# A change to a kernel

A Trainium2 kernel in raw Bass. Each change is traced through the code before it is run; then its result is given, and at the end why.

## The inputs

From the reference program:

~~~python
kernel_name = 'mk_conv_attn_hybrid_d2_conv_nchw256_r2_53d833'
~~~

The reference program's inputs, by name, type and shape:

~~~text
x: float32 [4, 128, 32, 32]
L0_conv_theta_w: float32 [64, 128]
L0_conv_phi_w: float32 [64, 128]
L0_conv_proj_w: float32 [128, 128]
L1_attn_Wk: float32 [128, 128]
L1_attn_bk: float32 [128]
L1_attn_Wq: float32 [128, 128]
L1_attn_bq: float32 [128]
L1_attn_Wv: float32 [128, 128]
L1_attn_bv: float32 [128]
L1_ffn_Wg: float32 [128, 8]
L1_ffn_bg: float32 [8]
L1_ffn_W1: float32 [8, 128, 512]
L1_ffn_b1: float32 [8, 512]
L1_ffn_W2: float32 [8, 512, 128]
L1_ffn_b2: float32 [8, 128]
~~~

## The kernel

This version passes the check below. Parts that the changes do not touch are left out, as marked.

~~~python
import math
from contextlib import ExitStack
import concourse.bass as bass
from concourse import mybir
F32 = mybir.dt.float32
# ... lines 6 to 11 stand in the diff
AX = mybir.AxisListType
P = 128
B = 4
S = 1024
T = S // P
TT = B * T
PAIRS = T // 2
# ... lines 19 to 22 left out
WS = 64.0
HALF = 512
VW = P + 1
CST = 128.0
RK = 0.5 ** (1.0 / 3.0)
TOP = 2.0 ** 15
E = 8
HID = 512
HC = HID // P
TR = 2 * P
CAP = TT * P + TR
CT = CAP // TR
MT = TT
FIRST = 8
SECOND = 8
THIRD = (2 * TT - E) // 2 - FIRST - SECOND
WHOLE = FIRST + SECOND + THIRD
HALVES = 2 * TT + E - 1 - 2 * WHOLE
REST = HALVES + HALVES % 2
# ... lines 42 to 47 stand in the diff
def build(nc, x, theta_w, phi_w, proj_w, Wk, bk, Wq, bq, Wv, bv, Wg, bg, W1, b1, W2, b2, out):
    ds = bass.ds
    with ExitStack() as ctx:
        def sb(name, shape, dt):
            return ctx.enter_context(nc.sbuf_tensor(name, shape, dt))
        def ps(name, shape, dt=F32):
            return ctx.enter_context(nc.psum_tensor(name, shape, dt))
        def sem(name):
            return ctx.enter_context(nc.semaphore(name))
        X = sb("X", [P, B, S], F32)
        X16 = sb("X16", [P, 2, S], F16)
# ... lines 59 to 65 stand in the diff
        VL = sb("VL", [P, 4, T, P], F16)
        EH = sb("EH", [P, 2, T, S], F16)
        EL = sb("EL", [P, 2, T, S], F16)
        E32 = sb("E32", [P, 2, S], F32)
        mx = sb("mx", [P, T], F32)
        mx16 = sb("mx16", [P, 2, PAIRS], F16)
        ident16 = sb("ident16", [P, P], F16)
        ident32 = sb("ident32", [P, P], F32)
        ones16 = sb("ones16", [P, P], F16)
        B2 = sb("B2", [P, P], F16)
        B232 = sb("B232", [P, P], F32)
        pick = sb("pick", [P, E, P], F16)
        W32 = sb("W32", [P, 5, P], F32)
        W16 = sb("W16", [P, 2, 3, 2, P], F16)
# ... lines 80 to 86 stand in the diff
        lnc = sb("lnc", [P, 2], F32)
        lnv = sb("lnv", [P, 2], F32)
# ... lines 89 to 97 left out
        WG16 = sb("WG16", [P, 2, E], F16)
# ... lines 99 to 101 left out
        topf = sb("topf", [P, 2, T], F32)
# ... lines 103 to 108 left out
        picked = sb("picked", [P, E, T], F16)
        tri = sb("tri", [P, P], F16)
# ... lines 111 to 116 left out
        posi = sb("posi", [P, 2, B * T], U32)
        gap = sb("gap", [P, B, T], F32)
# ... lines 119 to 127 stand in the diff
        half_ends = sb("half_ends", [P, MT], F32)
        iotaj = sb("iotaj", [P, max(REST, THIRD)], F32)
# ... lines 130 to 145 left out
        tabf = sb("tabf", [P, 2, WHOLE + REST], F32)
        tabi = sb("tabi", [P, 2, WHOLE + REST], I32)
        padrow = sb("padrow", [P, E], I32)
        ones16f = sb("ones16f", [P, 2 * E], F32)
        W1H = sb("W1H", [P, E * HID], F16)
        W1L = sb("W1L", [P, E * HID], F16)
        QK0 = QK[:].rearrange("p a b c -> p (a b c)")
        W2HL = QK0[:, 0:8 * S].rearrange("p (g k d) -> p g k d", g=E * HC, k=2)
# ... lines 154 to 161 stand in the diff
               for t in (EL0, QK0[:, 8 * S:]) for b in range(t.shape[1] // (2 * TR))]
        yid = sb("yid", [P, Y_BUFS, 2], U32)
        VL0 = VL[:].rearrange("p a t c -> p (a t c)")
# ... lines 165 to 171 stand in the diff
        PV = ps("PV", [P, 2, HALF])
        PR = ps("PR", [P, 2, HALF])
# ... lines 174 to 183 left out
        vecs = sem("vecs")
# ... lines 185 to 188 left out
        w1_in = sem("w1_in")
        w1_row_in = sem("w1_row_in")
        w1_zeroed = sem("w1_zeroed")
# ... lines 192 to 223 left out
        iotas = sem("iotas")
        tri_zero = sem("tri_zero")
        wexp_in = sem("wexp_in")
        wexp_scaled = sem("wexp_scaled")
# ... lines 228 to 234 left out
        scattered = [sem(f"scattered{c}") for c in range(B)]
# ... lines 236 to 242 left out
        pad_done = sem("pad_done")
        pad_static = sem("pad_static")
# ... lines 245 to 250 stand in the diff
        hl_ready = sem("hl_ready")
        y_full = sem("y_full")
# ... lines 253 to 308 left out
        def rows_half(h):
            return MX[:, h * HALF:(h + 1) * HALF].bitcast(F16)
# ... lines 311 to 331 left out
        def loads_of(j):
            return sum(16 if k < WHOLE else 16 * len(halves(k)) for k in range(j % IN_BUFS, j + 1, IN_BUFS))
        block = ctx.enter_context(nc.Block())
        @block.sync
        def _(sp):
# ... lines 337 to 341 left out
            for j, (w, bias) in enumerate(((Wq, bq), (Wk, bk), (Wv, bv))):
                sp.dma_start(W32[:, 2 + j, :], w).then_inc(b_in, 16)
                sp.dma_start(W0b[:, j, :], w[0, :].partition_broadcast(P)).then_inc(b_in, 16)
            sp.dma_start(Wg32[:], Wg).then_inc(g_in, 16)
            sp.dma_start(Wg0b[:], Wg[0, :].partition_broadcast(P)).then_inc(g_in, 16)
# ... lines 347 to 352 left out
                sp.dma_start(B232[r:r + E, :], b2).then_inc(b2_in, 16)
            def row(m, h):
# ... lines 355 to 369 stand in the diff
                    sp.dma_start(Xw.rearrange("p (e c d) -> p e c d", e=E, c=HC),
                                 W2.rearrange("e (c h) d -> h e c d", c=HC)).then_inc(wexp_in, 16)
                row(m, 0)
# ... lines 373 to 379 stand in the diff
                if m == 1:
# ... lines 381 to 399 stand in the diff
                    k = listed_at(j, q)
                    r = sp.value_load(tabi[0:1, 0, k:k + 1], min_val=0, max_val=2 * E * CT + E - 1)
                    sp.dma_start(tin[:, b, q], zbuf[ds(r * P, P), :]).then_inc(tin_full[b], 16)
# ... lines 403 to 416 left out
            sp.wait_ge(pad_static, 16 * 2 * E)
            sp.wait_ge(table_ready, 2)
            for c in range(2):
                sp.wait_ge(scattered[c], 16 * 2 * T)
            for j in range(FIRST):
                load_tile(j)
            sp.wait_ge(table_ready, 4)
            sp.wait_ge(scattered[2], 16 * 2 * T)
# ... lines 425 to 431 stand in the diff
            for j in range(FIRST + SECOND, WHOLE):
# ... lines 433 to 446 left out
        def _(pool):
            nc.gpsimd.memset(ident32[:], 0.0).then_inc(zero_ready, 1)
            pool.wait_ge(zero_ready, 1)
            nc.gpsimd.affine_select(out=ident32[:], in_=ident32[:], compare_op=ALU.not_equal, fill=1.0, base=0,
                                    pattern=[[-1, P]], channel_multiplier=1).then_inc(zero_ready, 1)
# ... lines 452 to 461 stand in the diff
            iot(iotaj[:], [[1, max(REST, THIRD)]], base=0, **kw).then_inc(iotas, 1)
            iot(ecap[:], [[CAP, E]], base=0, **kw).then_inc(iotas, 1)
            iot(ecapt[:], [[CT, E]], base=0, **kw).then_inc(iotas, 1)
            iot(ecaph[:], [[2 * CT, E]], base=0, **kw).then_inc(iotas, 1)
            iot(start[:], [[CAP, E]], base=0, **kw).then_inc(iotas, 1)
            nc.gpsimd.memset(restart[:], 1.0).then_inc(iotas, 1)
# ... lines 468 to 474 stand in the diff
            nc.gpsimd.memset(QK[0:CE, :, 1, :], 0.0).then_inc(preset, 1)
# ... lines 476 to 478 left out
            nc.gpsimd.memset(ZZ[:, :, 0:1], CST).then_inc(preset, 1)
            nc.gpsimd.memset(ZZ[:, :, P:P + 1], 0.0).then_inc(preset, 1)
# ... lines 481 to 487 left out
            def scatter(first, n):
                for k in range(first, first + n):
# ... lines 490 to 496 stand in the diff
            for s in STEPS:
# ... lines 498 to 501 left out
                def normalise(a_, i):
                    n = i + (PAIRS * a_ + 1)
                    t = ds(i * 2 + T * (a_ % B), 2)
                    k = ds(i * 2, 2)
# ... lines 506 to 512 left out
                    nc.gpsimd.tensor_tensor(ZZ[:, t, 1:P], ZC[:, :, 1:P], wide(rstd[:, a_ % 2, k], 1), ALU.mult)
                    nc.gpsimd.tensor_tensor(Z[:, :, 1:P], ZC[:, :, 1:P], wide(rstd[:, a_ % 2, k], 1), ALU.mult).then_inc(zh_ready, 1)
                def split_last(i):
                    pool.wait_ge(z_ready, i + 1)
                    t = T * (a % B) + 2 * i
                    nc.gpsimd.tensor_tensor(ZZ[:, t:t + 2, P + 1:2 * P], (Z, ZC)[i % 2][:, :, 1:P], ZZ[:, t:t + 2, 1:P],
                                            ALU.subtract).then_inc(z_split, 1)
                def split(a_, i):
                    pool.wait_ge(zh_ready, i + (PAIRS * a_ + 1))
                    t = ds(i * 2 + T * (a_ % B), 2)
                    nc.gpsimd.tensor_tensor(ZZ[:, t, P + 1:2 * P], Z[:, :, 1:P], ZZ[:, t, 1:P], ALU.subtract) \
                        .then_inc(z_split, 1)
                def e_low(w, i):
                    pool.wait_ge(sc_free, second_half(i + PAIRS * w, 1) + 2)
                    c = slice(HALF, S)
                    nc.gpsimd.tensor_tensor(EL[:, w % 2, ds(i * 2, 2), c], E32h[1], EH[:, w % 2, ds(i * 2, 2), c],
                                            ALU.subtract).then_inc(e32_free[1], 1)
                def e_low_first(i):
                    pool.wait_ge(sc_free, (2 if isinstance(i, int) and i == 0 else first_half(i, 1)) + 2)
                    c = slice(0, HALF)
                    nc.gpsimd.tensor_tensor(EL[:, 0, ds(i * 2, 2), c], E32h[0], EH[:, 0, ds(i * 2, 2), c],
# ... lines 534 to 541 left out
                    if late is not None:
                        e_low(*late)
# ... lines 544 to 552 stand in the diff
                                                ALU.subtract).then_inc(w1_augmented, 1)
                    pair(0, before)
                    if s == 2:
                        pool.wait_ge(w1_in, 32)
# ... lines 557 to 587 left out
            def put(j):
                b = j % Y_BUFS
                pool.wait_ge(y_ready, j + 1)
                for q in halves(j):
                    nc.gpsimd.indirect_dma_start(
                        out=ybuf, out_offset=bass.IndirectOffsetOnAxis(ap=yid[:, b, q:q + 1], axis=0),
                        in_=y32[b][:, q, :], in_offset=None).then_inc(y_out[b], 16)
# ... lines 595 to 597 left out
        def _(pe):
# ... lines 599 to 604 left out
            for s in STEPS:
# ... lines 606 to 616 left out
                def transposes(i):
# ... lines 618 to 621 left out
                    for h in range(2):
                        for q in range(2):
                            t = i * 2 + (T * (v % B) + q)
                            at = h * 256 + q * P
                            last = mm(o_[:, at:at + P], ZZ[:, ds(t, 1), h * P:(h + 1) * P], ident16[:], True, True)
# ... lines 627 to 629 left out
                def values(i, v=v):
# ... lines 631 to 635 left out
                    for q in range(2):
                        c = i * 256 + q * P
                        o_ = o[:, q * P:(q + 1) * P]
                        mm(o_, xh[:, ds(c, P)], W16[:, lay, 2, 0, :], True, False)
                        mm(o_, xh[:, ds(c, P)], W16[:, lay, 2, 1, :], False, False)
                        last = mm(o_, xl[:, ds(c, P)], W16[:, lay, 2, 0, :], False, True)
                    last.then_inc(pr_full[bank], 1)
                def projected(name, i, v=v):
# ... lines 644 to 647 left out
                    mm(o_, W16[:, lay, j, 0, :], xh[:, ds(i * 256, 256)], True, False)
                    mm(o_, W16[:, lay, j, 0, :], xl[:, ds(i * 256, 256)], False, False)
                    last = mm(o_, W16[:, lay, j, 1, :], xh[:, ds(i * 256, 256)], False, True)
# ... lines 651 to 900 left out
            FT = [PR[:, h, :].bitcast(F16) for h in range(2)]
            def rows_T(j):
                pe.wait_ge(tin_full[j % IN_BUFS], loads_of(j))
                if j >= 2:
                    pe.wait_ge(zt_ready, j - 1)
# ... lines 906 to 918 left out
            def hidden(j):
# ... lines 920 to 922 left out
                pe.wait_ge(zt_ready, j + 1)
                if j >= 2:
                    pe.wait_ge(hl_ready, j - 1)
                for q in (None,) if j < WHOLE else halves(j):
                    e = expert(j, q)
                    r = slice(0, TR) if q is None else slice(q * P, (q + 1) * P)
                    for c in range(HC):
                        o_ = WIDE[b][:, c * TR:(c + 1) * TR][:, r]
                        w = ds(e * HID + c * P, P)
                        mm(o_, W1H[:, w], zT[:, b, 0, r], True, False)
                        mm(o_, W1H[:, w], zT[:, b, 1, r], False, False)
                        last = mm(o_, W1L[:, w], zT[:, b, 0, r], False, True)
                last.then_inc(h_full, 1)
            def output(j):
# ... lines 937 to 940 left out
                for q in halves(j):
                    if q == 0 or j >= WHOLE:
                        e = expert(j, q)
                        both = [W2HL[:, ds(e * HC + c, 1), :, :] for c in range(HC)]
                        mine = pick[:, ds(e, 1), :]
                    o_ = MX[:, b * HALF + q * TR:b * HALF + (q + 1) * TR]
                    for c in range(HC):
                        k = slice(c * TR + q * P, c * TR + (q + 1) * P)
# ... lines 949 to 972 left out
            for j in range(2, NT):
                if j == FIRST:
                    pe.wait_ge(table_ready, 4)
                if j == FIRST + SECOND:
# ... lines 977 to 1003 left out
        def _(act):
            def cp(o, i_, scale=1.0):
                return nc.scalar.activation(o, i_, ACT.Copy, scale=scale)
            nc.scalar.preload_act_table_set("natural_log_exp_and_others")
            act.wait_ge(wt_full, 1)
            for j in range(2):
                for h in range(2):
                    cp(W16[:, 0, j, 0, CE * h:CE * h + CE], SC[:, 0, CE * j:CE * j + CE], WS)
            cp(W16[:, 0, 2, 0, :], SC[:, 0, P:2 * P], WS).then_inc(w_hi, 1)
            def later_weights():
                act.wait_ge(aug_full, 1)
                cp(WT32[:].rearrange("p a b -> p (a b)"), GR[:, 0:2 * P]).then_inc(aug_copied, 1)
                cp(W16[:, 1, 2, 0, :], W32[:, 4, :], WS)
                cp(WG16[:, 0, :], Wg32[:], WS).then_inc(w_hi, 1)
                act.wait_ge(b2_in, 32)
                act.wait_ge(b2_zeroed, 1)
                for r in (0, 32):
                    cp(B2[r:r + E, :], B232[r:r + E, :], WS).then_inc(b2_high, 1)
            def gram_high():
                act.wait_ge(gram_full, 1)
                cp(W16[:, 1, 0, 0, :], GR[:, 2 * P:3 * P], WS).then_inc(w_hi, 1)
            FT = [PR[:, h, 0:TR].bitcast(F16) for h in range(2)]
# ... lines 1026 to 1032 stand in the diff
                def high_x():
                    if v > 0:
# ... lines 1035 to 1037 left out
                    cp(X16h[:], X[:, v, :]).then_inc(x_hi, 1)
                def residual_stream(v, n):
                    act.wait_ge(mx_full, n)
                    cp(TOK[:, T * v:T * v + T, :], MX[:]).then_inc(mx_free, 1)
# ... lines 1042 to 1048 stand in the diff
                    o = X16 if v >= UNITS else QK[:, slot(v), 2:4, :]
                    cp(o[:, :, ds(i * 256, 256)], rows_product().rearrange("p (h c) -> p h c", h=2)) \
                        .then_inc(pr_free[bank], 1)
                def values(i, v=v):
                    bank, product_ = product(v, "values")
                    act.wait_ge(pr_full[bank], used(v, "values", i) + 1)
                    cp(VH[:, v % 4, ds(i * 2, 2), 0:P], product_, 1 / WS).then_inc(pr_high[bank], 1)
                def projected(name, i, v=v):
                    bank, product_ = product(v, name)
                    act.wait_ge(pr_full[bank], used(v, name, i) + 1)
                    c = ds(i * 256, 256)
                    if name == "queries":
                        cp(QH[:, slot(v), c], product_, 1 / WS).then_inc(pr_high[bank], 1)
                    else:
                        cp(KH[0:CE, slot(v), c], product_[0:CE, :], 1 / WS)
                        cp(KL[CE:P, slot(v), c], product_[CE:P, :], 1 / WS).then_inc(pr_high[bank], 1)
                def exponentials(x, i, p, h):
# ... lines 1066 to 1075 left out
                    nc.scalar.activation(EH[:, x % 2, ds(i * 2 + p, 1), c], SC[:, p, :], ACT.Exp, scale=sc) \
                        .then_inc(sc_free, 1)
                def rstds(a_, i):
                    k = i + (PAIRS * a_ + 1)
                    act.wait_ge(mv_ready, 2 * i + (T * a_ + 2))
                    nc.scalar.activation(lnv[:], mv[:, a_ % 2, ds(i * 2, 2), 1], ACT.Ln, bias=lnc[:, 0:1]) \
# ... lines 1082 to 1122 left out
                def normalise(a_, i):
# ... lines 1124 to 1126 left out
                    for q in range(2):
                        k = 2 * i + q
                        t = T * (a_ % B) + k
                        for o_ in ((Z, ZC)[n % 2][:, q, 1:P], ZZ[:, t, 1:P]):
# ... lines 1131 to 1133 left out
                def turned():
                    for h in range(2):
                        act.wait_ge(mx_full, n_mx + h + 1)
                        c = slice(h * HALF, (h + 1) * HALF)
                        cp(X16[:, :, c], rows_half(h).rearrange("p (k c) -> p k c", k=2)).then_inc(mx_free, 1)
                def second_weights(i):
                    act.wait_ge(wexp_in, 16)
                    g = slice(i * T, (i + 1) * T)
                    cp(W2HL[:, g, 0, :], Xg[:, g, :], WS).then_inc(wexp_scaled, 1)
# ... lines 1143 to 1185 left out
                def residual_half(w, h):
                    act.wait_ge(tok_full, 2 * (w - 1) + h + 1)
                    t = T * w + h * PAIRS
                    cp(TOK[:, t:t + PAIRS, :], PV[:, 1, :]).then_inc(tok_free, 1)
# ... lines 1190 to 1234 left out
            def gelu(j):
# ... lines 1236 to 1239 left out
                nc.scalar.activation(h_, h_, ACT.Gelu, scale=1 / WS).then_inc(h_ready, 1)
# ... lines 1241 to 1243 left out
                cp(high, h_).then_inc(hh_ready, 1)
# ... lines 1245 to 1251 left out
            def second_results(k):
                act.wait_ge(y_in[k], 16)
                for t in range(PAIRS * k, PAIRS * (k + 1)):
                    y = yin[t // T][:, t % T, 1, :]
                    last = cp(y, y, WT[:, 1, t:t + 1])
                last.then_inc(y_scaled, 1)
            def result(k):
                act.wait_ge(o_full, k + 1)
                c = slice(k % 2 * HALF, (k % 2 + 1) * HALF)
                cp(X[:, k // 2, c], WIDE[k // 2 % 2][:, c]).then_inc(o_ready, 1)
# ... lines 1262 to 1266 left out
            for k in range(2 * (B - 1) - 2, 2 * B):
                result(k)
# ... lines 1269 to 1282 stand in the diff
            nc.vector.memset(bases[:, 2 * E:], float(2 * E * CT))
            nc.vector.memset(rec[:], 0.0).then_inc(mx_free, 1)
# ... lines 1285 to 1288 left out
            nc.vector.memset(nt[:], 0.0).then_inc(pr_free[0], 1)
            nc.vector.memset(r0[:], 0.0).then_inc(pr_free[1], 1)
# ... lines 1291 to 1296 stand in the diff
                    w = W16[:, 0, j, :, CE * h:CE * h + CE]
                    nc.vector.scalar_tensor_tensor(out=w[:, 1, :], in0=SC[:, 0, CE * j:CE * j + CE], scalar=WS,
                                                   in1=w[:, 0, :], op0=ALU.mult, op1=ALU.subtract)
            nc.vector.scalar_tensor_tensor(out=W16[:, 0, 2, 1, :], in0=SC[:, 0, P:2 * P], scalar=WS,
                                           in1=W16[:, 0, 2, 0, :], op0=ALU.mult, op1=ALU.subtract).then_inc(w_ready, 1)
            def augment():
                dve.wait_ge(vecs, 2)
                dve.wait_ge(b_in, 16 * 9)
                nc.vector.scalar_tensor_tensor(out=W32[:, 2:5, :], in0=W0b[:], scalar=nvec[:, 0:1],
                                               in1=W32[:, 2:5, :], op0=ALU.mult, op1=ALU.add)
                dve.wait_ge(g_in, 48)
                nc.vector.scalar_tensor_tensor(out=Wg32[:], in0=Wg0b[:], scalar=nvec[:, 0:1], in1=Wg32[:],
                                               op0=ALU.mult, op1=ALU.add).then_inc(vecs, 1)
                dve.wait_ge(vecs, 3)
                nc.vector.tensor_scalar(Wg32[:], Wg32[:], svec[:, 0:1], None, ALU.mult)
                nc.vector.tensor_scalar(W32[:, 2:5, :], W32[:, 2:5, :], svec[:, 0:1], None, ALU.mult) \
                    .then_inc(augmented, 1)
            def later_weights():
                dve.wait_ge(w_hi, 3)
                for o, i_ in ((W16[:, 1, 0, :, :], GR[:, 2 * P:3 * P]), (W16[:, 1, 2, :, :], W32[:, 4, :])):
                    nc.vector.scalar_tensor_tensor(out=o[:, 1, :], in0=i_, scalar=WS, in1=o[:, 0, :], op0=ALU.mult,
                                                   op1=ALU.subtract).then_inc(w_ready, 1)
                nc.vector.scalar_tensor_tensor(out=WG16[:, 1, :], in0=Wg32[:], scalar=WS, in1=WG16[:, 0, :],
                                               op0=ALU.mult, op1=ALU.subtract).then_inc(w_ready, 1)
                dve.wait_ge(b2_high, 2)
                r = slice(32, 32 + E)
# ... lines 1323 to 1329 stand in the diff
                links += 1
                instruction.then_inc(chain, 1)
                dve.wait_ge(chain, links)
            def tops(c):
# ... lines 1334 to 1338 left out
                    nc.vector.max_index(topi[:, t, :], top[:, t, :], lg[:, t, :])
                nc.vector.tensor_tensor(gap[:, c, :], top[:, :, 1], top[:, :, 0], ALU.subtract).then_inc(gap_ready, 1)
# ... lines 1341 to 1347 stand in the diff
                link(last)
                nc.vector.tensor_tensor(picked[:], hot[:, 0], hot[:, 1], ALU.add).then_inc(picked_ready, 1)
            def weigh(part, t):
                dve.wait_ge(egap_ready, part)
                link(nc.vector.tensor_scalar(den[:, t], egap[:, t], 1.0, WS, ALU.add, ALU.mult))
                link(nc.vector.reciprocal(WT[:, 0, t], den[:, t]))
                link(nc.vector.tensor_tensor(WT[:, 1, t], egap[:, t], WT[:, 0, t], ALU.mult))
            def place(c):
# ... lines 1356 to 1359 left out
                link(nc.vector.tensor_tensor_scan(flat(befo), sums_[:, E * T - 1:2 * E * T - 1], flat(restart), 0.0,
                                                  ALU.add, ALU.mult))
                link(nc.vector.tensor_tensor(rank_base[:], befo[:], start[:].unsqueeze(2).to_broadcast([P, E, T]),
                                             ALU.add))
                nc.vector.tensor_tensor(flat(rows), sums_[:, 0:E * T], flat(rank_base), ALU.add)
                last = nc.vector.tensor_tensor(start[:], rank_base[:, :, T - 1],
                                               sums_[:, E * T:].rearrange("p (e t) -> p e t", e=E)[:, :, T - 1], ALU.add)
# ... lines 1367 to 1386 left out
            def segment_ends(segs):
                link(nc.vector.tensor_tensor_scan(ends[:, 0:segs], ones16f[:, 0:segs], tiles[:, 0:segs], 0.0, ALU.mult,
                                                  ALU.add))
# ... lines 1390 to 1398 left out
            def summed_past(at, n, segs):
                link(nc.vector.reduce_sum(tabf[:, 1, at:at + n], by_tile(past_at, n, segs), AX.X))
            def summed_jumps(at, n, segs):
                link(nc.vector.reduce_sum(tabf[:, 0, at:at + n], by_tile(jump_at, n, segs), AX.X))
            def listed(at, n, segs):
                j0 = slice(at, at + n)
                nc.vector.scalar_tensor_tensor(out=tabi[:, 0, j0], in0=tabf[:, 0, j0], scalar=bases[:, 0:1],
                                               in1=iotaj[:, 0:n], op0=ALU.add, op1=ALU.add).then_inc(table_ready, 1)
                if segs > E:
                    link(nc.vector.scalar_tensor_tensor(out=tabf[:, 1, j0], in0=by_tile(past_at, n, segs)[:, :, E - 1],
                                                        scalar=float(-E), in1=tabf[:, 1, j0], op0=ALU.mult,
                                                        op1=ALU.add))
                nc.vector.tensor_scalar(tabi[:, 1, j0], tabf[:, 1, j0], float(E - 1), None, ALU.min) \
                    .then_inc(table_ready, 1)
            def not_done(until_=takes[:, 0:E], k=0):
                link(nc.vector.tensor_tensor(bases[:, k:k + E], ecapt[:], done[:], ALU.add))
                link(nc.vector.tensor_tensor(tiles[:, k:k + E], until_, done[:], ALU.subtract))
            def taken(n, segs=E):
# ... lines 1417 to 1419 left out
                for k in range(0, segs, E):
                    link(nc.vector.tensor_tensor(done[:], done[:], takes[:, k:k + E], ALU.add))
            def third_tiles():
                link(nc.vector.tensor_tensor(until[:], touched_tiles[:], whole_tiles[:], ALU.min))
                not_done(until[:])
                link(nc.vector.tensor_tensor(bases[:, E:2 * E], ecapt[:], until[:], ALU.add))
                link(nc.vector.tensor_tensor(tiles[:, E:2 * E], whole_tiles[:], until[:], ALU.subtract))
            def last_halves():
                link(nc.vector.tensor_scalar(done[:], done[:], 2.0, None, ALU.mult))
                link(nc.vector.tensor_tensor(until[:], done[:], touched[:], ALU.max))
                link(nc.vector.tensor_tensor(bases[:, 0:E], ecaph[:], done[:], ALU.add))
                link(nc.vector.tensor_tensor(tiles[:, 0:E], until[:], done[:], ALU.subtract))
                link(nc.vector.tensor_tensor(bases[:, E:2 * E], ecaph[:], until[:], ALU.add))
                link(nc.vector.tensor_tensor(tiles[:, E:2 * E], total[:], until[:], ALU.subtract))
            for s in STEPS:
# ... lines 1435 to 1443 left out
                def low(o, i_, hi, scale=1 / WS):
                    return nc.vector.scalar_tensor_tensor(out=o, in0=i_, scalar=scale, in1=hi, op0=ALU.mult,
                                                          op1=ALU.subtract)
                def values(i):
                    bank, product_ = product(v, "values")
                    dve.wait_ge(pr_high[bank], highs(v, "values", i) + 1)
                    low(VL[:, v % 4, ds(i * 2, 2), :], product_.rearrange("p (t c) -> p t c", c=P),
                        VH[:, v % 4, ds(i * 2, 2), 0:P]).then_inc(pr_free[bank], 1)
                def queries(i):
                    bank, product_ = product(v, "queries")
                    dve.wait_ge(pr_high[bank], highs(v, "queries", i) + 1)
                    c = ds(i * 256, 256)
                    r_ = slice(CE if v < B else 0, P)
                    low(QL[r_, slot(v), c], product_[r_, :], QH[r_, slot(v), c]).then_inc(pr_free[bank], 1)
                def keys(i):
                    bank, product_ = product(v, "keys")
                    dve.wait_ge(pr_high[bank], highs(v, "keys", i) + 1)
                    c = ds(i * 256, 256)
# ... lines 1462 to 1467 left out
                def scaled(h):
# ... lines 1469 to 1471 left out
                    nc.vector.tensor_scalar(mx16[:, h, :], mx[:, PAIRS * h:PAIRS * (h + 1)],
                                            -1.0 / (TOP if m < B else CST), None, ALU.mult).then_inc(mx_scaled, 1)
# ... lines 1474 to 1477 left out
                def e_low(i):
# ... lines 1479 to 1481 left out
                    nc.vector.tensor_tensor(EL[:, u % 2, ds(i * 2, 2), c], E32h[0], EH[:, u % 2, ds(i * 2, 2), c],
# ... lines 1483 to 1492 left out
                def residual(i, p):
                    k = i * 2 + (T * a + p)
                    t = ds(i * 2 + (T * (a % B) + p), 1)
                    dve.wait_ge(rec_ready, k + 1)
                    nc.vector.scalar_tensor_tensor(out=TOK[:, t, :], in0=PV[:, p, 0:P], scalar=rec[:, 0:1],
                                                   in1=TOK[:, t, :], op0=ALU.mult, op1=ALU.add).then_inc(pv_free, 1)
                def statistics(i, p):
                    nc.vector.bn_stats(stats[:, p, :], TOK[:, ds(i * 2 + (T * (a % B) + p), 1), :]) \
# ... lines 1501 to 1506 left out
                def newton_slope(a_, i):
                    dve.wait_ge(newton, i * 3 + (3 * PAIRS * a_ + 1))
                    nc.vector.scalar_tensor_tensor(out=nt2[:], in0=mv[:, a_ % 2, 2 * i:2 * i + 2, 1], scalar=EPS,
                                                   in1=nt[:], op0=ALU.add, op1=ALU.mult).then_inc(newton, 1)
# ... lines 1511 to 1521 left out
                def split(a_, i):
# ... lines 1523 to 1525 left out
                    nc.vector.tensor_tensor(ZZ[:, t:t + 2, P + 1:2 * P], (Z, ZC)[n % 2][:, :, 1:P], ZZ[:, t:t + 2, 1:P],
                                            ALU.subtract).then_inc(z_split, 1)
                def logits_whole():
# ... lines 1529 to 1534 left out
                    nc.vector.tensor_scalar(LG[:, v % 2], product_.rearrange("p (t e) -> p t e", e=E), 1 / WS, None,
                                            ALU.mult).then_inc(read, 1)
                    dve.wait_ge(read, n + (1 if s > UNITS else 2))
                def second_weights(i):
                    dve.wait_ge(wexp_scaled, PAIRS + (i + 2) % PAIRS + 1)
                    g = slice(i * T, (i + 1) * T)
                    nc.vector.scalar_tensor_tensor(out=W2HL[:, g, 1, :], in0=Xg[:, g, :], scalar=WS,
                                                   in1=W2HL[:, g, 0, :], op0=ALU.mult, op1=ALU.subtract) \
                        .then_inc(wexp_lo, 1)
                def first_weights(i):
# ... lines 1545 to 1551 stand in the diff
                routed = v is not None and v >= UNITS and not whole(v)
                def pair(i, before):
# ... lines 1554 to 1603 left out
                    if u == UNITS - 1 and i == PAIRS - 1:
                        counted_tiles(takes[:, 0:E], ALU.is_ge, TR, TR)
                def first_sums():
                    summed_past(0, FIRST, E)
                    summed_jumps(0, FIRST, E)
# ... lines 1609 to 1631 left out
                    if i > 0:
                        split(a, i - 1)
# ... lines 1634 to 1639 stand in the diff
                    statistics(0, 0)
                    sums(0, 1)
# ... lines 1642 to 1653 left out
                    segments_past(FIRST, E)
                    segment_jumps(FIRST, E)
# ... lines 1656 to 1660 left out
                    listed(0, FIRST, E)
                    last_unit_pair(2)
                    taken(FIRST)
# ... lines 1664 to 1707 left out
                nc.vector.tensor_tensor(low_, h_, high, ALU.subtract).then_inc(hl_ready, 1)
            def output(j):
# ... lines 1710 to 1721 stand in the diff
            def first_result(t):
                return nc.vector.scalar_tensor_tensor(out=TOK[:, t, :], in0=yin[t // T][:, t % T, 0, :],
                                                      scalar=WT[:, 0, t:t + 1], in1=TOK[:, t, :], op0=ALU.mult,
                                                      op1=ALU.add)
            def mix_half(k):
# ... lines 1727 to 1733 left out
                nc.vector.tensor_tensor(TOK[:, t, :], TOK[:, t, :], yin[k // 2][:, at, 1, :], ALU.add) \
                    .then_inc(summed, PAIRS)
                dve.wait_ge(summed, PAIRS * (k + 1))
            def mix_quarter(k):
# ... lines 1738 to 1741 left out
                for t in (t0, t0 + 1):
                    dve.wait_ge(mixed, t - (B - 1) * T + 1)
                    nc.vector.scalar_tensor_tensor(out=TOK[:, t, :], in0=yin[B - 1][:, t % T, 1, :],
                                                   scalar=WT[:, 1, t:t + 1], in1=TOK[:, t, :], op0=ALU.mult,
                                                   op1=ALU.add).then_inc(summed, 1)
            second_weights(1)
            counted_tiles(takes[:, 0:E], ALU.is_ge, TR, TR)
            counted_tiles(touched[:], ALU.is_gt, 0, P)
            counted_tiles(touched_tiles[:], ALU.is_gt, 0, TR)
# ... lines 1751 to 1753 left out
            for j in range(NT):
# ... lines 1755 to 1765 left out
                if j == 2:
                    summed_past(FIRST, SECOND, E)
                    summed_jumps(FIRST, SECOND, E)
                    listed(FIRST, SECOND, E)
                if j == 3:
                    taken(SECOND)
                if j == 4:
                    counted_tiles(whole_tiles[:], ALU.is_gt, P, TR)
# ... lines 1774 to 1780 left out
                if j == 7:
                    summed_past(FIRST + SECOND, THIRD, 2 * E)
                    summed_jumps(FIRST + SECOND, THIRD, 2 * E)
                    listed(FIRST + SECOND, THIRD, 2 * E)
# ... lines 1785 to 1809 left out
_SHAPES = {"x": (B, P, S), "L1_attn_bk": (1, P), "L1_attn_bq": (1, P), "L1_attn_bv": (1, P),
           "L1_ffn_bg": (1, E), "L1_ffn_b1": (1, E * HID), "L1_ffn_b2": (E, P)}
def kernel(**inputs):
# ... lines 1813 to 1817 left out
    for name in _INS:
# ... lines 1819 to 1821 left out
        args.append(nc.dram_tensor(f"in_{name}_dram", a.shape, mybir.dt.from_np(a.dtype), kind="ExternalInput").ap())
# ... lines 1823 to 1826 left out
~~~

## The check

Each version is built for the chip and then run in the instruction-level simulator with its race detector on. The run must end, and the outputs must be finite and agree with the reference within bounds. A version can fail by a data race, a semaphore race, a deadlock, NaN or inf, wrong values, a read of memory that it has not written, or a refusal by the build. The simulator fills memory that was never written with NaN and refuses most reads of bytes that still belong to an earlier tile.

## Change 1, to the kernel above

~~~diff
--- before.py
+++ after.py
@@ -6,6 +6,7 @@
 F16 = mybir.dt.float16
 BF16 = mybir.dt.bfloat16
 I32 = mybir.dt.int32
+I16 = mybir.dt.int16
 U32 = mybir.dt.uint32
 ALU = mybir.AluOpType
 ACT = mybir.ActivationFunctionType
@@ -42,6 +43,7 @@
 NT = WHOLE + REST // 2
 EARLY = WHOLE + E // 2
 ROW = 2 * P + 4
+SENT = 2 * P
 PADS = E + E
 IN_BUFS = 8
 Y_BUFS = 24
@@ -59,7 +61,7 @@
         X16h, X16l = (X16[:, j] for j in range(2))
         TOK = sb("TOK", [P, TT, P], F32)
         ZZ = sb("ZZ", [P, TT, ROW], F16)
-        ZN = ZZ[:, :, 2 * P:ROW].bitcast(I32)
+        first_of, row_of = (ZZ[:, :, k].bitcast(I16) for k in (P, 2 * P))
         QK = sb("QK", [P, 3, 4, S], F16)
         QH, QL, KH, KL = (QK[:, :, j, :] for j in range(4))
         VH = sb("VH", [P, 4, T, VW], F16)
@@ -80,7 +82,7 @@
         W0b = sb("W0b", [P, 3, P], F32)
         WT32 = sb("WT32", [P, 2, P], F32)
         nvec = sb("nvec", [P, 1], F32)
-        svec = sb("svec", [P, 2], F32)
+        svec = sb("svec", [P, 1], F32)
         rec = sb("rec", [P, 1], F32)
         stats = sb("stats", [P, 2, 6], F32)
         mv = sb("mv", [P, 2, T, 2], F32)
@@ -119,9 +121,13 @@
         egap = sb("egap", [P, B * T], F32)
         den = sb("den", [P, B * T], F32)
         spare = sb("spare", [P, 1], F32)
+        spare2 = sb("spare2", [P, 1], F32)
+        svec1 = sb("svec1", [P, 1], F32)
         WT = sb("WT", [P, 2, TT], F32)
-        padid = sb("padid", [P, PADS, 2], I32)
-        zer = sb("zer", [P, 2 * P], F16)
+        token_row = sb("token_row", [P, TT], I32)
+        pad_row = sb("pad_row", [P, PADS], I32)
+        pad_row16 = sb("pad_row16", [P, PADS], I16)
+        pad = sb("pad", [P, SENT], F16)
         EH0, EH1 = (EH[:, j].rearrange("p a b -> p (a b)") for j in range(2))
         EL0, EL1 = (EL[:, j].rearrange("p a b -> p (a b)") for j in range(2))
         E32h = [E32[:, h].rearrange("p (t n) -> p t n", t=2) for h in range(2)]
@@ -154,8 +160,8 @@
         W10b = [t[:].bitcast(F32) for t in (W1H, W1L)]
         Xw = X[:].rearrange("p a b -> p (a b)")
         Xg = Xw.rearrange("p (g d) -> p g d", g=E * HC)
-        tin = EH0[:, 0:IN_BUFS * 2 * ROW].rearrange("p (b q r) -> p b q r", q=2, r=ROW)
-        zT = EH0[:, IN_BUFS * 2 * ROW:IN_BUFS * 2 * ROW + 4 * TR].rearrange("p (b h r) -> p b h r", b=2, h=2)
+        tin = EH0[:, 0:IN_BUFS * 2 * SENT].rearrange("p (b q r) -> p b q r", q=2, r=SENT)
+        zT = EH0[:, IN_BUFS * 2 * SENT:IN_BUFS * 2 * SENT + 4 * TR].rearrange("p (b h r) -> p b h r", b=2, h=2)
         hh, hl = (EH1[:, at:at + 2 * HC * TR].rearrange("p (b r) -> p b r", b=2)
                   for at in (4 * TR, 4 * TR + 2 * HC * TR))
         y32 = [t.bitcast(F32)[:, TR * b:TR * (b + 1)].rearrange("p (q c) -> p q c", q=2)
@@ -165,7 +171,7 @@
         half = EL1.shape[1] // 2
         yin = [t.bitcast(F32).rearrange("p (t s c) -> p t s c", t=T, s=2)
                for t in (EL1[:, 0:half], EL1[:, half:], VL0, EH0[:, half:])]
-        zbuf = nc.dram_tensor("zbuf", [E * CAP + E * P, ROW], F16, kind="Internal").ap()
+        zbuf = nc.dram_tensor("zbuf", [E * CAP + E * P, SENT], F16, kind="Internal").ap()
         ybuf = nc.dram_tensor("ybuf", [2 * TT * P + PADS * P, P], F32, kind="Internal").ap()
         SC = ps("SC", [P, 2, HALF])
         MX = ps("MX", [P, S])
@@ -245,6 +251,7 @@
         tin_full = [sem(f"tin_full{b}") for b in range(IN_BUFS)]
         zt_full = sem("zt_full")
         zt_ready = sem("zt_ready")
+        zt_preset = sem("zt_preset")
         h_full = sem("h_full")
         h_ready = sem("h_ready")
         hh_ready = sem("hh_ready")
@@ -355,15 +362,17 @@
                 sp.wait_ge(mx_scaled, 2 * m + h + 1)
                 sp.dma_start(QL[0:1, slot(m), h * HALF:(h + 1) * HALF], mx16[:, h, :]).then_inc(row_in[h], 16)
             def expert_first_rows():
+                sp.wait_ge(w1_zeroed, 2)
                 for e in range(E):
-                    sp.dma_start(W10b[e // PAIRS][:, e % PAIRS * HID:(e % PAIRS + 1) * HID],
-                                 W1[e, 0, :].partition_broadcast(P)).then_inc(w1_row_in, 16)
+                    sp.dma_start(W10b[e // PAIRS][0:P - 1, e % PAIRS * HID:(e % PAIRS + 1) * HID],
+                                 W1[e, 0, :].partition_broadcast(P - 1)).then_inc(w1_row_in, 16)
             def unused_tiles():
-                sp.wait_ge(iotas, 7)
+                sp.wait_ge(iotas, 9)
                 unused = zbuf[E * CAP:, :].rearrange("(n p) r -> n p r", p=P)
                 for n in range(E):
-                    sp.dma_start(unused[n, :, 0:2 * P], zer[:]).then_inc(pad_static, 16)
-                    sp.dma_start(unused[n, :, 2 * P:ROW], padid[:, E + n].bitcast(F16)).then_inc(pad_static, 16)
+                    sp.dma_start(unused[n, :, 0:SENT - 1], pad[:, 0:SENT - 1]).then_inc(pad_static, 16)
+                    sp.dma_start(unused[n, :, SENT - 1:], pad_row16[:, E + n:E + n + 1].bitcast(F16)) \
+                        .then_inc(pad_static, 16)
             for m in range(UNITS):
                 if m == UNITS - 1:
                     sp.wait_ge(wexp_lo, PAIRS)
@@ -373,7 +382,8 @@
                 if m == 2:
                     sp.wait_ge(x_lo, B)
                     sp.wait_ge(mx_full, mx_base(1) + 1)
-                    sp.dma_start(Xw.rearrange("p (e h) -> p e h", e=E), W1.rearrange("e d h -> d e h")).then_inc(w1_in, 16)
+                    sp.dma_start(Xw[0:P - 1].rearrange("p (e h) -> p e h", e=E),
+                                 W1.rearrange("e d h -> d e h")[1:P]).then_inc(w1_in, 16)
                 row(m, 1)
                 if m == 0:
                     expert_first_rows()
@@ -381,19 +391,19 @@
                     unused_tiles()
                 if m == 2:
                     sp.wait_ge(w1_in, 16)
-                    sp.dma_start(Xw[0:1], b1).then_inc(w1_in, 16)
-            def pad(e):
+                    sp.dma_start(Xw[P - 1:P], b1).then_inc(w1_in, 16)
+            def pad_after(e):
                 r = sp.value_load(padrow[0:1, e:e + 1], min_val=e * CAP, max_val=e * CAP + TT * P)
                 rows_ = zbuf[ds(r, P), :]
-                sp.dma_start(rows_[:, 0:2 * P], zer[:]).then_inc(pad_done, 16)
-                sp.dma_start(rows_[:, 2 * P:ROW], padid[:, e].bitcast(F16)).then_inc(pad_done, 16)
+                sp.dma_start(rows_[:, 0:SENT - 1], pad[:, 0:SENT - 1]).then_inc(pad_done, 16)
+                sp.dma_start(rows_[:, SENT - 1:], pad_row16[:, e:e + 1].bitcast(F16)).then_inc(pad_done, 16)
             def load_tile(j):
                 b = j % IN_BUFS
                 if j >= IN_BUFS:
                     sp.wait_ge(y_ready, j - IN_BUFS + 1)
                 if j < WHOLE:
                     r = sp.value_load(tabi[0:1, 0, j:j + 1], min_val=0, max_val=E * CT - 1)
-                    sp.dma_start(tin[:, b], zbuf[ds(r * TR, TR), :].rearrange("(q p) r -> p q r", q=2)) \
+                    sp.dma_start(tin[:, b], zbuf[ds(r * TR, TR), :].rearrange("(p q) r -> p q r", q=2)) \
                         .then_inc(tin_full[b], 16)
                     return
                 for q in halves(j):
@@ -425,7 +435,7 @@
             sp.wait_ge(pad_ready, 1)
             for j in range(FIRST, FIRST + SECOND):
                 load_tile(j)
-                pad(j - FIRST)
+                pad_after(j - FIRST)
             sp.wait_ge(pad_done, 16 * 2 * E)
             sp.wait_ge(table_ready, 6)
             sp.wait_ge(scattered[3], 16 * 2 * T)
@@ -452,10 +462,17 @@
             pool.wait_ge(zero_ready, 2)
             nc.gpsimd.tensor_copy(ident16[:], ident32[:]).then_inc(const_ready, 1)
             iot = nc.gpsimd.iota
-            iot(ZN[:, :, 0], [[2 * P, TT]], base=0, channel_multiplier=2).then_inc(iotas, 1)
-            nc.gpsimd.memset(padid[:, :, 1], 2 * E).then_inc(iotas, 1)
-            iot(padid[:, :, 0], [[P, PADS]], base=2 * TT * P - 1, channel_multiplier=1).then_inc(iotas, 1)
-            nc.gpsimd.memset(zer[:], 0.0).then_inc(iotas, 1)
+            iot(token_row[:], [[2 * P, TT]], base=0, channel_multiplier=2).then_inc(iotas, 1)
+            iot(pad_row[:], [[P, PADS]], base=2 * TT * P - 1, channel_multiplier=1).then_inc(iotas, 1)
+            nc.gpsimd.memset(pad[:], 0.0).then_inc(iotas, 1)
+            nc.gpsimd.memset(svec1[:], WS).then_inc(iotas, 1)
+            pool.wait_ge(iotas, 4)
+            nc.gpsimd.affine_select(out=svec1[:], in_=svec1[:], compare_op=ALU.not_equal, fill=WS / CST, base=1 - P,
+                                    pattern=[[0, 1]], channel_multiplier=1).then_inc(iotas, 1)
+            nc.gpsimd.memset(pad[:, P - 1:P].bitcast(I16), 2 * E).then_inc(iotas, 1)
+            nc.gpsimd.tensor_copy(pad_row16[:], pad_row[:]).then_inc(iotas, 1)
+            nc.gpsimd.tensor_copy(row_of, token_row[:]).then_inc(iotas, 1)
+            nc.gpsimd.memset(spare2[:], 0.0).then_inc(iotas, 1)
             kw = dict(channel_multiplier=0, allow_small_or_imprecise_dtypes=True)
             iot(iota_e[:], [[1, E], [0, T]], base=0, **kw).then_inc(iotas, 1)
             iot(half_ends[:], [[P, MT]], base=0, **kw).then_inc(iotas, 1)
@@ -468,7 +485,7 @@
             nc.gpsimd.memset(ones16f[:], 1.0).then_inc(iotas, 1)
             nc.gpsimd.memset(tri[:], 1.0).then_inc(tri_zero, 1)
             pool.wait_ge(tri_zero, 1)
-            pool.wait_ge(iotas, 13)
+            pool.wait_ge(iotas, 18)
             nc.gpsimd.affine_select(out=tri[:], in_=tri[:], compare_op=ALU.is_gt, fill=0.0, base=0,
                                     pattern=[[1, P]], channel_multiplier=-1).then_inc(iotas, 1)
             nc.gpsimd.memset(restart[:, :, 0:1], 0.0).then_inc(iotas, 1)
@@ -490,7 +507,7 @@
                     t, q = divmod(k, 2)
                     nc.gpsimd.indirect_dma_start(
                         out=zbuf, out_offset=bass.IndirectOffsetOnAxis(ap=posi[:, q, t:t + 1], axis=0),
-                        in_=ZZ[:, t, :], in_offset=None).then_inc(scattered[t // T], 16)
+                        in_=ZZ[:, t, 1:1 + SENT], in_offset=None).then_inc(scattered[t // T], 16)
             IN_UNIT = 4
             pool.wait_ge(x_hi, 2)
             nc.gpsimd.tensor_tensor(X16l[:], X[:, 1, :], X16h[:], ALU.subtract).then_inc(x_lo, 1)
@@ -544,9 +561,6 @@
                 if s < UNITS - 1:
                     if s == 1:
                         pool.wait_ge(w1_row_in, 16 * E)
-                        for t in W10b:
-                            nc.gpsimd.memset(t[0:1, :], 0.0).then_inc(w1_zeroed, 1)
-                        pool.wait_ge(w1_zeroed, 2)
                     def expert_rows(i):
                         c = slice(i * S, (i + 1) * S)
                         nc.gpsimd.tensor_tensor(Xw[:, c], Xw[:, c], W10b[i // 2][:, i % 2 * S:(i % 2 + 1) * S],
@@ -1026,7 +1040,10 @@
             def rows_T(j):
                 act.wait_ge(zt_full, j + 1)
                 r = slice(0, len(halves(j)) * P)
-                cp(zT[:, j % 2, :, r], FT[j % 2].rearrange("p (h r) -> p h r", h=2)[:, :, r]).then_inc(zt_ready, 1)
+                if j == 0:
+                    act.wait_ge(zt_preset, 2)
+                cp(zT[0:P - 1, j % 2, :, r], FT[j % 2].rearrange("p (h r) -> p h r", h=2)[0:P - 1, :, r]) \
+                    .then_inc(zt_ready, 1)
             for s in STEPS:
                 u, a, m, v = roles(s)
                 n_mx = mx_pairs(s)
@@ -1042,7 +1059,7 @@
                 def first_weights(i):
                     act.wait_ge(w1_augmented, HIGH_AFTER[i])
                     c = slice(i * S, (i + 1) * S)
-                    cp(W1H[:, c], Xw[:, c], svec[:, 1:2]).then_inc(wexp_scaled, 1)
+                    cp(W1H[:, c], Xw[:, c], svec1[:]).then_inc(wexp_scaled, 1)
                 def transposed(i):
                     bank, product_ = product(v, "rows")
                     act.wait_ge(pr_full[bank], used(v, "rows", i) + 1)
@@ -1269,14 +1286,12 @@
         @block.vector
         def _(dve):
             nc.vector.memset(nvec[:], -1.0)
-            nc.vector.memset(svec[:, 0:1], 1.0)
-            nc.vector.memset(svec[:, 1:2], WS).then_inc(vecs, 1)
+            nc.vector.memset(svec[:], 1.0).then_inc(vecs, 1)
             nc.vector.memset(ones16[:], 1.0).then_inc(const_ready, 1)
             nc.vector.memset(B2[:], 0.0).then_inc(b2_zeroed, 1)
             dve.wait_ge(vecs, 1)
             nc.vector.memset(nvec[0:1, :], 0.0)
-            nc.vector.memset(svec[0:1, 0:1], 1.0 / CST)
-            nc.vector.memset(svec[0:1, 1:2], WS / CST).then_inc(vecs, 1)
+            nc.vector.memset(svec[0:1], 1.0 / CST).then_inc(vecs, 1)
             nc.vector.memset(VH[:, :, :, P:VW], 1.0)
             nc.vector.memset(done[:], 0.0)
             nc.vector.memset(bases[:, 0:2 * E], float(E * CT))
@@ -1291,6 +1306,8 @@
             nc.vector.memset(mv[:], 0.0).then_inc(pr_free[2], 1)
             nc.vector.memset(nt2[:], 0.0).then_inc(pv_free, 2)
             nc.vector.memset(rstd[:], 0.0).then_inc(z_split, 1)
+            for t in W10b:
+                nc.vector.memset(t[96:P, :], 0.0).then_inc(w1_zeroed, 1)
             dve.wait_ge(w_hi, 1)
             for j in range(2):
                 for h in range(2):
@@ -1323,7 +1340,7 @@
                 nc.vector.scalar_tensor_tensor(out=B2[r, :], in0=B232[r, :], scalar=WS, in1=B2[r, :], op0=ALU.mult,
                                                op1=ALU.subtract).then_inc(b2_ready, 1)
             dve.wait_ge(const_ready, 2)
-            dve.wait_ge(iotas, 15)
+            dve.wait_ge(iotas, 20)
             links = 0
             def link(instruction):
                 nonlocal links
@@ -1341,7 +1358,7 @@
                 link(nc.vector.memset(spare[:], 0.0))
                 link(nc.vector.tensor_copy(topf[:], topi[:, :, 0:2].rearrange("p t s -> p s t")))
             def picks(c):
-                nc.vector.tensor_copy(ZN[:, T * c:T * c + T, 1], topf[:, 0, :])
+                nc.vector.tensor_copy(first_of[:, T * c:T * c + T], topf[:, 0, :])
                 for q in range(2):
                     last = nc.vector.tensor_tensor(hot[:, q], iota_e[:],
                                                    topf[:, q:q + 1, :].to_broadcast([P, E, T]), ALU.is_equal)
@@ -1545,7 +1562,7 @@
                     dve.wait_ge(wexp_scaled, i + 1)
                     dve.wait_ge(w1_augmented, LOW_AFTER[i])
                     c = slice(i * S, (i + 1) * S)
-                    nc.vector.scalar_tensor_tensor(out=W1L[:, c], in0=Xw[:, c], scalar=svec[:, 1:2], in1=W1H[:, c],
+                    nc.vector.scalar_tensor_tensor(out=W1L[:, c], in0=Xw[:, c], scalar=svec1[:], in1=W1H[:, c],
                                                    op0=ALU.mult, op1=ALU.subtract).then_inc(wexp_lo, 1)
                 on_a, on_m, on_u, on_v = (r is not None for r in (a, m, u, v))
                 first_before = pair_before(s)
@@ -1634,6 +1651,8 @@
                 if s == UNITS:
                     for part in (newton_square, newton_slope, newton_end, shift):
                         part(*first_before)
+                    for h in range(2):
+                        nc.vector.memset(zT[96:P, :, h, :], (CST, 0.0)[h]).then_inc(zt_preset, 1)
                     sums(0, 0)
                     residual(0, 0)
                     written(0, 0)
@@ -1710,12 +1729,12 @@
                 b = j % Y_BUFS
                 if j >= Y_BUFS:
                     dve.wait_ge(y_out[b], 32 * (j // Y_BUFS))
-                words = tin[:, j % IN_BUFS, :, 2 * P:ROW].bitcast(I32)
+                first_, row_ = (tin[:, j % IN_BUFS, :, k].bitcast(I16) for k in (P - 1, SENT - 1))
                 n = len(halves(j))
                 for r in (slice(0, 2),) if j < WHOLE else [slice(q, q + 1) for q in halves(j)]:
                     k = listed_at(j, r.start)
-                    nc.vector.scalar_tensor_tensor(out=yid[:, b, r], in0=words[:, r, 1], scalar=tabf[:, 1, k:k + 1],
-                                                   in1=words[:, r, 0], op0=ALU.not_equal, op1=ALU.add)
+                    nc.vector.scalar_tensor_tensor(out=yid[:, b, r], in0=first_[:, r], scalar=tabf[:, 1, k:k + 1],
+                                                   in1=row_[:, r], op0=ALU.not_equal, op1=ALU.add)
                 dve.wait_ge(y_full, j + 1)
                 sums = MX[:, (j % 2) * HALF:(j % 2 + 1) * HALF].rearrange("p (q k d) -> p q d k", q=2, k=2)
                 nc.vector.reduce_sum(y32[b][:, 0:n, :], sums[:, 0:n], AX.X).then_inc(y_ready, 1)
~~~

### Trace

**Step 1, the hunks in order.**
- The names `I16` and `SENT = 256` are added.
- `ZN` goes. `first_of` and `row_of` are int16 views of ZZ columns 128 and 256.
- `svec` shrinks to one column. `svec1`, `spare2`, `token_row`, `pad_row`, `pad_row16` and `pad` replace `padid` and `zer`.
- `tin` and `zT` are re-laid in EH0, and `zbuf` rows become 256 wide.
- Semaphore `zt_preset` is added.
- SP: the W1 first rows and W1 go to partitions 0..126 and b1 to 127. Pad writes change, `pad` is renamed `pad_after`, and `load_tile` uses `(p q)`.
- Pool: new constants, `iotas` counts 9, 18 and 20, the scatter source is `1:1 + SENT`, and its W10b memsets are removed.
- ACT: `rows_T` copies 127 partitions after `zt_preset`. `svec1` is the scale.
- DVE: W10b memsets, zT memsets, `first_of` written in `picks`, and int16 words read in `output`.

**Step 2, iotas counts.** Do the constants match? Old: 4, then iota_e, half_ends, iotaj, ecap, ecapt, ecaph, start, restart and ones16f make 13, and two more make 15. New: token_row 1, pad_row 2, pad 3, svec1 4, affine_select 5, pad column 6, pad_row16 7, row_of 8, spare2 9. Nine more make 18 and two more 20. The waits `iotas, 18` and `iotas, 20` agree. `pool.wait_ge(iotas, 4)` covers all four inputs of instructions 5 to 8. SP needs 3, 6 and 7 and waits for 9. All increments come from Pool.

**Step 3, the new constants.** `svec1` tests p + 1 - 128 not equal to 0, so only partition 127 takes WS/CST. The largest token row is 256*31 + 254 = 8190. The largest pad_row is 8191 + 15*128 + 127 = 10238. Both fit int16 and are exact through fp32. As fp16 bits, 10238 is 0x27FE, which is finite, and first experts 0..7 and 16 are subnormals. No NaN pattern reaches the PE. The operands are in SBUF, so GpSimd may use them, and 2-byte starts are element-aligned.

**Step 4, the sent row.** Source columns 1..256 give index 0..126 = high z 1..127, 127 = `first_of`, 128..254 = low z, 255 = `row_of`. Is every byte written? The high and low parts are written by `normalise` and `split`, column 128 by the Pool preset and then `picks`, and column 256 by the `row_of` copy before `iotas` reaches 18. `picks` precedes `link(last)` on DVE, so its copy is complete before the positions that the scatter uses. The shape is [128, 256] against zbuf's 256.

**Step 5, column 128 is also read by PE.** `ZZ[:, ds(t, 1), h * P:(h + 1) * P]` with h = 1 starts at column 128, which must be 0.0 there. Could `first_of` arrive first? `picks(c)` uses `topf`, which comes from the logits of chunk c, which come from the transposes of v = 8 + c over the same tokens. Layer-2 transposes of that chunk are earlier still. The data dependence orders the write after the last read. Other chunks are other columns.

**Step 6, pads.** `pad[:, 0:255]` holds zeros with 16 at index 127. The last column comes from `pad_row16[:, E + n]` as [128, 1]. Together they fill the row with two DMAs each, so `16 * 2 * E` stands for both `pad_static` and `pad_done`. In `output`, 16 differs from any expert, giving 8192 or more after +1, past the 8192 real rows. The largest is 10239, and ybuf has 8192 + 2048 = 10240 rows, so it is in bounds.

**Step 7, load_tile order.** With `(p q)`, partition p holds rows 2p and 2p+1. Does any consumer need the old order? A whole tile has one expert, and each row carries its own `row_`, read at [p, q], the same position as its result. The permutation is harmless. Half tiles still load P consecutive rows. `tin[:, b]` is [128, 2, 256] and the source matches.

**Step 8, EH0 layout.** tin takes 8*2*256 = 4096 elements and zT takes 4096..5119 of 8192. yin[3] is EH0[4096:], so it overlaps zT, as it overlapped 4160..5183 before. The load of yin[3] is left out. It must follow the last zT use, and tin is now wholly outside it.

**Step 9, zT preset.** Does the memset at s == UNITS race with attention? roles() is not printed. `last_unit_pair(2)` sits in that step beside `residual(0, 0)`, which indicates a = 7, reading EH[:, 1]. EH0 held unit 6. The memset stands after `newton_square` and its companions for `first_before`, which need both statistics of unit 6's last pair. Those need the residual from PV, hence the PE's last reads of EH0, since matmuls complete in program order. The `e_low` reads of EH feed those same matmuls. The EH0 readers are therefore closed under that indexing.
ACT `rows_T(0)` waits `zt_preset, 2`, which the two memsets over h supply. Is there a cycle? Tile 0 needs `table_ready` 2, which DVE gives later in its own stream, so the preset is always earlier. ACT then overwrites partitions 96..126 and never 127, in both zT buffers. PE sees it through `zt_ready`. Start partition 96 is a quadrant boundary.

**Step 10, arithmetic of the hidden layer.** zT row i < 127 is z[i+1] and Xw row i is W1[i+1] - W1[0]. Row 127 of Xw is b1 - 0, scaled by WS/CST, against CST in zT h = 0 and 0 in h = 1, so the product is WS*b1. All row indices shifted together. Pad rows now get b1, finite, and land in pad rows of ybuf.

**Step 11, W10b.** DVE zeroes partitions 96..127 of both tensors, each giving one increment. SP waits `w1_zeroed, 2` before DMAs to 0..126. The memsets precede `dve.wait_ge(w_hi, 1)`, so SP cannot be stuck. Pool reads partition 127 after `w1_row_in` 128, reached through SP's wait, so the removed memsets and their wait lose nothing printed. The W1 DMA has 127 partitions: one engine, 127*8 runs, far below 65,535 descriptors, as the Trainium skill limits HWDGE. It is slow but complete. b1 goes to partition 127 after `w1_in, 16`, and Pool waits 32.

**Step 12, svec and svec1.** `vecs` still counts 1, 2, 3. ACT reads `svec1` after `w1_augmented`, from Pool instructions past its `iotas, 18` wait. DVE reads it after `iotas, 20`. Both printed uses of `svec[:, 1:2]` are replaced.

**Step 13, output words and names.** `first_` and `row_` are [128, 2] int16, both start at partition 0, and the output is uint32 [128, 2]. The scalar is [128, 1] fp32. The function name `pad` would have shadowed the tensor inside SP, but it is `pad_after` in the definition and in the printed call. The tensors' sizes grow by roughly a hundred bytes per partition.

**Step 14, weighing.** No count, index or shape disagrees. The riskiest new access is the zT memset in EH0 while attention drains, closed by `part(*first_before)` before it and `act.wait_ge(zt_preset, 2)` after it. What remains is hidden uses of old names and the unprinted roles. The forecast is a pass.

Verdict before the run: it passes the check (chance of passing: 86 in 100).

### Result

The version was refused by the build.

~~~text
ValueError: Your last dimension for zbuf ap.ap=[[256, 128]] isn't contiguous! This results in O(n) DMAs for 1 element each. Fix or silence with `dma_start(..., allow_slow_non_contiguous=True)` or `with nc.allow_non_contiguous_dma(reason=...)`, which add [1, 1] padding
  line 1843, in kernel: build(nc, *args, out)
  line 342, in build: @block.sync
  line 391, in _: unused_tiles()
  line 374, in unused_tiles: sp.dma_start(unused[n, :, SENT - 1:], pad_row16[:, E + n:E + n + 1].bitcast(F16)) \
~~~

## Trying a fix

The message refuses a DMA whose zbuf side is `[[256, 128]]`: 128 rows, a pitch of 256 elements (`SENT`), and no unit-step dimension left. It arises in `unused_tiles`, where `unused[n, :, SENT - 1:]` names one fp16 element per row, filled from one column of `pad_row16`. Step 6 checked bytes and counts of this write, not its runs. Before the change, the id and the expert formed a contiguous run of four fp16 elements, `2 * P:ROW`; moving the id alone into the last column left a run of one. `pad_after` makes the same write through `rows_[:, SENT - 1:]` and would be refused next. A repair can supply a contiguous tail of more than one element. Index 254 of a pad row is a low z value, zero, so a zero beside the id in `pad_row16` gives a run of two for 64 more bytes per partition less 32 already held, with both DMA counts kept.

~~~diff
--- before.py
+++ after.py
@@ -127,5 +127,5 @@
         token_row = sb("token_row", [P, TT], I32)
         pad_row = sb("pad_row", [P, PADS], I32)
-        pad_row16 = sb("pad_row16", [P, PADS], I16)
+        pad_row16 = sb("pad_row16", [P, PADS, 2], I16)
         pad = sb("pad", [P, SENT], F16)
         EH0, EH1 = (EH[:, j].rearrange("p a b -> p (a b)") for j in range(2))
@@ -368,9 +368,9 @@
                                  W1[e, 0, :].partition_broadcast(P - 1)).then_inc(w1_row_in, 16)
             def unused_tiles():
-                sp.wait_ge(iotas, 9)
+                sp.wait_ge(iotas, 10)
                 unused = zbuf[E * CAP:, :].rearrange("(n p) r -> n p r", p=P)
                 for n in range(E):
-                    sp.dma_start(unused[n, :, 0:SENT - 1], pad[:, 0:SENT - 1]).then_inc(pad_static, 16)
-                    sp.dma_start(unused[n, :, SENT - 1:], pad_row16[:, E + n:E + n + 1].bitcast(F16)) \
+                    sp.dma_start(unused[n, :, 0:SENT - 2], pad[:, 0:SENT - 2]).then_inc(pad_static, 16)
+                    sp.dma_start(unused[n, :, SENT - 2:], pad_row16[:, E + n].bitcast(F16)) \
                         .then_inc(pad_static, 16)
             for m in range(UNITS):
@@ -396,6 +396,6 @@
                 r = sp.value_load(padrow[0:1, e:e + 1], min_val=e * CAP, max_val=e * CAP + TT * P)
                 rows_ = zbuf[ds(r, P), :]
-                sp.dma_start(rows_[:, 0:SENT - 1], pad[:, 0:SENT - 1]).then_inc(pad_done, 16)
-                sp.dma_start(rows_[:, SENT - 1:], pad_row16[:, e:e + 1].bitcast(F16)).then_inc(pad_done, 16)
+                sp.dma_start(rows_[:, 0:SENT - 2], pad[:, 0:SENT - 2]).then_inc(pad_done, 16)
+                sp.dma_start(rows_[:, SENT - 2:], pad_row16[:, e].bitcast(F16)).then_inc(pad_done, 16)
             def load_tile(j):
                 b = j % IN_BUFS
@@ -471,5 +471,6 @@
                                     pattern=[[0, 1]], channel_multiplier=1).then_inc(iotas, 1)
             nc.gpsimd.memset(pad[:, P - 1:P].bitcast(I16), 2 * E).then_inc(iotas, 1)
-            nc.gpsimd.tensor_copy(pad_row16[:], pad_row[:]).then_inc(iotas, 1)
+            nc.gpsimd.memset(pad_row16[:, :, 0], 0).then_inc(iotas, 1)
+            nc.gpsimd.tensor_copy(pad_row16[:, :, 1], pad_row[:]).then_inc(iotas, 1)
             nc.gpsimd.tensor_copy(row_of, token_row[:]).then_inc(iotas, 1)
             nc.gpsimd.memset(spare2[:], 0.0).then_inc(iotas, 1)
@@ -486,5 +487,5 @@
             nc.gpsimd.memset(tri[:], 1.0).then_inc(tri_zero, 1)
             pool.wait_ge(tri_zero, 1)
-            pool.wait_ge(iotas, 18)
+            pool.wait_ge(iotas, 19)
             nc.gpsimd.affine_select(out=tri[:], in_=tri[:], compare_op=ALU.is_gt, fill=0.0, base=0,
                                     pattern=[[1, P]], channel_multiplier=-1).then_inc(iotas, 1)
@@ -1341,5 +1342,5 @@
                                                op1=ALU.subtract).then_inc(b2_ready, 1)
             dve.wait_ge(const_ready, 2)
-            dve.wait_ge(iotas, 20)
+            dve.wait_ge(iotas, 21)
             links = 0
             def link(instruction):
~~~

Both tail writes now carry two adjacent fp16 elements, zero and the id, and the first write ends at index 253, so each pad row is still filled once. The extra memset adds one to `iotas`, and the waits become 10, 19 and 21; `pad_static` and `pad_done` keep their counts. The risks are a wait on `iotas` in left-out lines, little spare SBUF, and a fault elsewhere in this large change that the early refusal hid. A pass is likelier than not. Chance of passing: 74 in 100.

The patched version passed the check.

The run confirms that a two-element tail with `iotas` waits of 10, 19 and 21 passes; no chip ran it, and no run tested `pad_after` alone. The patch cures the fault for the check and keeps the 256-element rows, at the cost of one more Pool memset and 32 more bytes per partition: `pad_row16` grows from 32 to 64.

## Why change 1 failed

The deciding rule for this raw Bass kernel is the builder's, and it comes from the message: the last dimension of a DMA's pattern must be contiguous unless the caller opts out. The Trainium skill's DMA page gives the cost behind it, one descriptor per element for a non-contiguous last dimension. Before the change the narrow tail write met the rule because it carried two int32 words, the row number and the expert.

On a chip. The build refuses this version, so no program exists and nothing reaches a chip.

The trace in hindsight. Step 6 went wrong. It noted that two DMAs fill the row and closed on semaphore totals and value bounds, and never wrote out the destination's steps, though the printed `zbuf` shape and the slice give them. The skill's DMA rules warn about a strided last dimension, and step 11 counted descriptors for W1 without turning the same look on these stores. Step 14's "No count, index or shape disagrees" was no test of this, since the two sides did agree in shape. The patched version changes neither the row's length nor the number of DMAs.

Step 6 also misquotes the operand, which is `pad_row16[:, E + n:E + n + 1]`. Step 3 calls first experts 0..7 subnormals, but expert 0 is an fp16 zero; its conclusion that no NaN pattern arises is unaffected. The "roughly a hundred bytes" of growth in step 13 is right as a sum of tensor sizes: 128 for `token_row`, 96 for `pad_row` and `pad_row16` and 8 for `spare2` and `svec1`, less 132 for `padid` and `svec`, make 100. The patched version makes it 132.

To carry over. To be kept for raw Bass: when a change narrows a DMA's column slice of a DRAM row to one element, write out the resulting step and count pairs: without a contiguous last dimension the builder refuses the transfer unless it is explicitly allowed.
